# Layer-norm statistics split into per-link steps and interleaved with the other work in the schedule, with double-buffered statistics tensors

A Trainium2 kernel in raw Bass, reviewed for correctness before it was run.

## The reference

~~~python
import numpy as np
import jax
import jax.numpy as jnp
def _softmax(x, axis=-1):
    return jax.nn.softmax(x, axis=axis)
def _gelu(x):
    return jax.nn.gelu(x, approximate=True)
def _silu(x):
    return jax.nn.silu(x)
def _sigmoid(x):
    return jax.nn.sigmoid(x)
def _layernorm(x, axis=-1, eps=1e-05):
    m = jnp.mean(x, axis=axis, keepdims=True)
    v = jnp.var(x, axis=axis, keepdims=True)
    return (x - m) / jnp.sqrt(v + eps)
def _scatter_add(tgt, idx, src, axis=0):
    return tgt.at[idx].add(src)
def _segment_sum(src, seg, n):
    return jax.ops.segment_sum(src, seg, n)
kernel_name = 'mk_hybrid_d1_jaxref_r8_543819'
def setup_inputs(seed: int=0):
    np.random.seed(seed)
    _w = jnp.asarray
    def _L0_attn_a_setup():
        import jax, jax.numpy as jnp
        import numpy as np
        H = 512
        D = H // 4
        key = jax.random.key(seed)
        k1, k2, k3, k4, k5 = jax.random.split(key, 5)
        x = jax.random.normal(k1, (4, 512, H), dtype=jnp.float32)
        s_in = 1.0 / np.sqrt(H)
        Wqkv = jax.random.normal(k2, (H, 3 * D), dtype=jnp.float32) * s_in
        bqkv = jax.random.normal(k3, (3 * D,), dtype=jnp.float32) * 0.01
        Wo = jax.random.normal(k4, (D, H), dtype=jnp.float32) * (1.0 / np.sqrt(D))
        bo = jax.random.normal(k5, (H,), dtype=jnp.float32) * 0.01
        return {'x': x, 'Wqkv': Wqkv, 'bqkv': bqkv, 'Wo': Wo, 'bo': bo}
    _L0_attn_a_in = _L0_attn_a_setup()
    def _L0_attn_b_setup():
        import jax, jax.numpy as jnp
        import numpy as np
        B, S, D = (2, 256, 512)
        H = 32
        HD = D // H
        THETA = 10000.0
        def _rope_cos_sin(seq_len, head_dim, theta=THETA):
            inv = 1.0 / theta ** (np.arange(0, head_dim, 2)[:head_dim // 2].astype(np.float32) / head_dim)
            t = np.arange(seq_len)
            f = np.outer(t, inv).astype(np.float32)
            return (jnp.asarray(np.cos(f)), jnp.asarray(np.sin(f)))
        def _apply_rotary(x, cos, sin):
            xr = x.astype(jnp.float32).reshape(*x.shape[:-1], HD // 2, 2)
            x0, x1 = (xr[..., 0], xr[..., 1])
            c = cos[None, :, None, :]
            s = sin[None, :, None, :]
            o0 = x0 * c - x1 * s
            o1 = x0 * s + x1 * c
            return jnp.stack((o0, o1), axis=-1).reshape(*x.shape[:-1], HD)
        key = jax.random.key(seed)
        ks = jax.random.split(key, 5)
        std = 0.02
        return {'x': jax.random.normal(ks[0], (B, S, D), dtype=jnp.float32), 'wq': jax.random.normal(ks[1], (D, D), dtype=jnp.float32) * std, 'wk': jax.random.normal(ks[2], (D, D), dtype=jnp.float32) * std, 'wv': jax.random.normal(ks[3], (D, D), dtype=jnp.float32) * std, 'wo': jax.random.normal(ks[4], (D, D), dtype=jnp.float32) * std}
    _L0_attn_b_in = _L0_attn_b_setup()
    def _L0_ffn_setup():
        import jax, jax.numpy as jnp
        import numpy as np
        NIBBLE_MASK = 15
        def _dequant_weight(qweight, scale, zero):
            q = qweight.astype(jnp.int32)
            low = q & NIBBLE_MASK
            high = q >> 4 & NIBBLE_MASK
            OC = q.shape[0]
            w_int = jnp.stack([high, low], axis=-1).reshape(OC, -1)
            return (w_int.astype(scale.dtype) - zero) * scale
        key = jax.random.key(seed)
        k1, k2, k3, k4, k5 = jax.random.split(key, 5)
        B, S, IC, OC = (4, 512, 512, 512)
        inp = {'input': jax.random.normal(k1, (B, S, IC), dtype=jnp.float32), 'qweight': jax.random.randint(k2, (OC, IC // 2), 0, 32, dtype=jnp.int32), 'scale': jax.random.uniform(k3, (OC, 1), dtype=jnp.float32, minval=0.01, maxval=0.05), 'zero': jax.random.uniform(k4, (OC, 1), dtype=jnp.float32, minval=0.0, maxval=15.0), 'bias': jax.random.normal(k5, (OC,), dtype=jnp.float32)}
        return inp
    _L0_ffn_in = _L0_ffn_setup()
    _d = {'L0_attn_a_x': _L0_attn_a_in['x'], 'L0_attn_a_Wqkv': _L0_attn_a_in['Wqkv'], 'L0_attn_a_bqkv': _L0_attn_a_in['bqkv'], 'L0_attn_a_Wo': _L0_attn_a_in['Wo'], 'L0_attn_a_bo': _L0_attn_a_in['bo'], 'L0_attn_b_wq': _L0_attn_b_in['wq'], 'L0_attn_b_wk': _L0_attn_b_in['wk'], 'L0_attn_b_wv': _L0_attn_b_in['wv'], 'L0_attn_b_wo': _L0_attn_b_in['wo'], 'L0_ffn_qweight': _L0_ffn_in['qweight'], 'L0_ffn_scale': _L0_ffn_in['scale'], 'L0_ffn_zero': _L0_ffn_in['zero'], 'L0_ffn_bias': _L0_ffn_in['bias']}
    _x0 = _d['L0_attn_a_x']
    _d['L0_attn_a_x'] = jax.random.normal(jax.random.fold_in(jax.random.key(seed), 1), (4, 256, 512), dtype=_x0.dtype)
    del _x0
    return _d
def reference(L0_attn_a_x, L0_attn_a_Wqkv, L0_attn_a_bqkv, L0_attn_a_Wo, L0_attn_a_bo, L0_attn_b_wq, L0_attn_b_wk, L0_attn_b_wv, L0_attn_b_wo, L0_ffn_qweight, L0_ffn_scale, L0_ffn_zero, L0_ffn_bias):
    def _L0_attn_a_ref(x, Wqkv, bqkv, Wo, bo):
        import jax, jax.numpy as jnp
        import numpy as np
        H = 512
        D = H // 4
        B, S, C = x.shape
        d = C // 4
        qkv = jnp.einsum('bsc,cf->bsf', x, Wqkv) + bqkv
        qkv = qkv.reshape(B, S, 3, d)
        q, k, v = (qkv[:, :, 0], qkv[:, :, 1], qkv[:, :, 2])
        scale = 1.0 / jnp.sqrt(jnp.float32(d)).astype(x.dtype)
        attn = jnp.einsum('bqd,bkd->bqk', q, k) * scale
        attn = jax.nn.softmax(attn, axis=-1)
        out = jnp.einsum('bqk,bkd->bqd', attn, v)
        return jnp.einsum('bqd,dc->bqc', out, Wo) + bo
    def _L0_attn_b_ref(x, wq, wk, wv, wo):
        import jax, jax.numpy as jnp
        import numpy as np
        B, S, D = (2, 256, 512)
        H = 32
        HD = D // H
        THETA = 10000.0
        def _rope_cos_sin(seq_len, head_dim, theta=THETA):
            inv = 1.0 / theta ** (np.arange(0, head_dim, 2)[:head_dim // 2].astype(np.float32) / head_dim)
            t = np.arange(seq_len)
            f = np.outer(t, inv).astype(np.float32)
            return (jnp.asarray(np.cos(f)), jnp.asarray(np.sin(f)))
        def _apply_rotary(x, cos, sin):
            xr = x.astype(jnp.float32).reshape(*x.shape[:-1], HD // 2, 2)
            x0, x1 = (xr[..., 0], xr[..., 1])
            c = cos[None, :, None, :]
            s = sin[None, :, None, :]
            o0 = x0 * c - x1 * s
            o1 = x0 * s + x1 * c
            return jnp.stack((o0, o1), axis=-1).reshape(*x.shape[:-1], HD)
        b, s, d = x.shape
        q = (x @ wq).reshape(b, s, H, HD)
        k = (x @ wk).reshape(b, s, H, HD)
        v = (x @ wv).reshape(b, s, H, HD)
        cos, sin = _rope_cos_sin(s, HD)
        q = _apply_rotary(q, cos, sin)
        k = _apply_rotary(k, cos, sin)
        scale = 1.0 / jnp.sqrt(jnp.float32(HD))
        scores = jnp.einsum('bqhd,bkhd->bhqk', q, k) * scale
        causal = jnp.tril(jnp.ones((s, s), dtype=bool))
        scores = jnp.where(causal[None, None], scores, jnp.finfo(scores.dtype).min)
        probs = jax.nn.softmax(scores, axis=-1)
        out = jnp.einsum('bhqk,bkhd->bqhd', probs, v).reshape(b, s, d)
        return out @ wo
    def _L0_ffn_ref(input, qweight, scale, zero, bias):
        import jax, jax.numpy as jnp
        import numpy as np
        NIBBLE_MASK = 15
        def _dequant_weight(qweight, scale, zero):
            q = qweight.astype(jnp.int32)
            low = q & NIBBLE_MASK
            high = q >> 4 & NIBBLE_MASK
            OC = q.shape[0]
            w_int = jnp.stack([high, low], axis=-1).reshape(OC, -1)
            return (w_int.astype(scale.dtype) - zero) * scale
        weight = _dequant_weight(qweight, scale, zero).astype(input.dtype)
        out = jnp.einsum('bsi,oi->bso', input, weight) + bias
        return out
    x = L0_attn_a_x
    x = x + _L0_attn_a_ref(_layernorm(x, axis=-1), L0_attn_a_Wqkv, L0_attn_a_bqkv, L0_attn_a_Wo, L0_attn_a_bo)
    x = x + _L0_ffn_ref(_layernorm(x, axis=-1), L0_ffn_qweight, L0_ffn_scale, L0_ffn_zero, L0_ffn_bias)
    x = x + _L0_attn_b_ref(_layernorm(x, axis=-1), L0_attn_b_wq, L0_attn_b_wk, L0_attn_b_wv, L0_attn_b_wo)
    x = x + _L0_ffn_ref(_layernorm(x, axis=-1), L0_ffn_qweight, L0_ffn_scale, L0_ffn_zero, L0_ffn_bias)
    return x
_drawn_inputs = setup_inputs
def setup_inputs(seed=0):
    import zlib
    import numpy as np
    out = dict(_drawn_inputs(seed))
    spreads = {}
    factors = {'L0_attn_a_bqkv': 7.945,
     'L0_attn_a_bo': 6.715,
     'L0_attn_b_wq': 8.0,
     'L0_attn_b_wk': 8.0,
     'L0_attn_b_wv': 3.114,
     'L0_attn_b_wo': 3.146,
     'L0_ffn_zero': 8.0}
    for name, (base, spread) in spreads.items():
        noise = np.random.default_rng([zlib.crc32(name.encode()), seed]).standard_normal(out[name].shape)
        drawn = base * np.exp(spread * noise) if base else spread * noise
        out[name] = jnp.asarray(drawn.astype(out[name].dtype))
    for name, factor in factors.items():
        out[name] = (out[name] * factor).astype(out[name].dtype)
    return out
~~~

## The kernel before

This version passed the check below.

Parts that the change does not touch are left out, as marked.

~~~python
from contextlib import ExitStack
import numpy as np
import concourse.bass as bass
from concourse import mybir
F32 = mybir.dt.float32
F32R = mybir.dt.float32r
BF16 = mybir.dt.bfloat16
I32 = mybir.dt.int32
ALU = mybir.AluOpType
ACT = mybir.ActivationFunctionType
AX = mybir.AxisListType.X
P = 128
B, S, C = 4, 256, 512
NT = S // P
KT = C // P
DA = C // 4
H, HD = 32, 16
THETA = 10000.0
EPS = 1e-5
UH = P // HD
NU = B * KT
GH = 4
NG = UH // GH
Q_PARTS = (0, 0, 0, 1, 1, 2)
K_PARTS = (0, 1, 2, 0, 1, 0)
KROWS = HD * len(Q_PARTS)
SROWS = KROWS + 2
QK_SLOTS = 4
V_SLOTS = 3
MASKED = -1.0e30
RSQRT_MAGIC = float(0x5F3759DF - (1 << 30) - (1 << 22))
BANKS = 8
BANK = 512
def rope_tables():
    inv = 1.0 / THETA ** (np.arange(0, HD, 2)[:HD // 2].astype(np.float32) / HD)
    f = np.outer(np.arange(S), inv).astype(np.float32)
    pair = (np.arange(P) % HD) // 2
    sign = np.where(np.arange(P) % 2 == 0, -1.0, 1.0).astype(np.float32)
    cos = np.cos(f).T[pair]
    sin = np.sin(f).T[pair] * sign[:, None]
    return np.ascontiguousarray(np.stack([cos, sin], 1).astype(np.float32))
def schedule():
    chain = [("LN", 1), ("T", 1), ("QKV",), ("SA",), ("SM",), ("ET",), ("OA",), ("WA",), ("LN", 2), None,
             ("T", 2), ("F", 2, 0), ("F", 2, 1)]
    beside = {0: [("LN", 1, 1), ("WQ",), ("DQ",)], 2: [("WT", 0)], 3: [("WT", 1)], 4: [("WT", 2)], 5: [("WT", 3)],
              6: [("WB", 0)], 7: [("WB", 1)], 8: [("WB", 2)],
              13: [("LN", 3, 0)], 15: [("T", 3, 0), ("PROJ", 0)], 16: [("PROJ", 1), ("P1", 0)],
              17: [("VP", 0), ("P2", 0), ("P1", 1)], 18: [("P3", 0), ("PROJ", 2), ("P2", 1), ("LN", 3, 1)]}
    steps = []
    for turn in range(len(chain) + 2 * (B - 1)):
        for b in range(B):
            k = turn - 2 * b
            if 0 <= k < len(chain) and chain[k]:
                st = chain[k]
# ... lines 55 to 90 left out
        if b and k == 2:
            steps += [("LN", 4, b - 1)]
        if b and k == 3:
            steps += [("F", 4, b - 1, 1)]
        if k == 3 and b + 2 < B:
            steps += [("LN", 3, b + 2)]
        steps += [("PV", i, 0)]
        if i + 2 < NU:
            steps += [("S", i + 2, 1)]
        if nxt:
            steps += [("P1", i + 4)]
    last = B - 1
    return steps + [("PV", NU - 1, 1), ("NRM", NU - 1), ("DT", last), ("WO", last, 0), ("WO", last, 1),
                    ("LN", 4, last), ("T", 4, last), ("F", 4, last, 0), ("F", 4, last, 1)]
JOBS = {"WT": 1, "T": 2, "QKV": 2, "SA": 1, "ET": 1, "OA": 1, "WA": NT, "F": 1, "PROJ": 1, "VP": 1, "MT": 1,
        "PV": 1, "NRM": 1, "DT": 2, "WO": 1}
def xn_slot(s, b):
    return (b % 2, b % 2, 1, 0)[s - 1]
def hybrid_block_kernel(nc, x, Wqkv, bqkv, Wo, bo, wq, wk, wv, wo, qweight, scale, zero, bias, rope, out):
    steps = schedule()
    count, nth = {}, {}
    for st in steps:
        nth[st] = count.get(st[0], 0)
        count[st[0]] = nth[st] + 1
    bank_of, before, owner, turn, scores_on = {}, {}, [None] * BANKS, 0, False
    taken_by_scores = []
    for st in steps:
# ... lines 118 to 121 left out
        for job in jobs:
            turn += 1
            bank = 6 + turn % 2 if scores_on else turn % BANKS
            bank_of[job], before[job], owner[bank] = bank, owner[bank], job
    def job_count(job):
        if job[0] == "VA":
            return nth[("SA", job[1])] + 1
        return nth[job[:-1]] * JOBS[job[0]] + job[-1] + 1
    xt_slot, xt_before, xn_before, holder, xn_holder = {}, {}, {}, {}, {}
    for st in steps:
        if st[0] == "T":
            s, b = st[1:]
            slot = (b % 2, b % 2, 2, 0)[s - 1]
            xt_slot[st], xt_before[st] = slot, holder.get(slot)
            holder[slot] = {1: ("QKV", b, 1), 2: ("F", 2, b, 1, 0), 3: ("VP", 2 * b + 1, 0), 4: ("F", 4, b, 1, 0)}[s]
        if st[0] == "LN":
            s, b = st[1:]
            slot = xn_slot(s, b)
            xn_before[st] = xn_holder.get(slot)
            xn_holder[slot] = ("T", s, b, 1)
    def last_reader(job):
        return ("PROJ", job[1] * 2 + 1, 0) if job and job[0] == "VP" else job
    with ExitStack() as ctx:
        def sb(name, shape, dt, where=ctx):
            return where.enter_context(nc.sbuf_tensor(name, shape, dt))
        def sem(name):
            return ctx.enter_context(nc.semaphore(name))
        psum = ctx.enter_context(nc.psum_tensor("psum", [P, BANKS * BANK], F32))
        def bank(k, n=1):
            return psum[:, k * BANK:(k + n) * BANK]
        X = sb("X", [P, B, NT, C], F32)
# ... lines 153 to 155 left out
        row_sum = sb("row_sum", [P, 2, B, NT], F32)
        prod = sb("prod", [P, C], F32)
        wb_hi = sb("wb_hi", [P, 3, KT, C], F32R)
        wb_lo = sb("wb_lo", [P, 3, KT, C], F32R)
        wo_sb = sb("wo_sb", [P, KT, C], F32)
        XN = sb("XN", [P, 3, NT, C], F32)
        XT_hi = sb("XT_hi", [P, 3, KT, S], F32R)
        XT_lo = sb("XT_lo", [P, 3, KT, S], F32R)
        bias_f = sb("bias_f", [P, C], F32)
        ident = sb("ident", [P, P], F32)
        ident_h = sb("ident_h", [P, P], BF16)
        tri = sb("tri", [P, P], BF16)
        stats = sb("stats", [P, NT, 6], F32)
        mv = sb("mv", [P, NT, 2], F32)
        mhalf_var = sb("mhalf_var", [P, NT], F32)
        rstd = sb("rstd", [P, NT], F32)
        newton = sb("newton", [P, NT], F32)
        offset = sb("offset", [P, NT], F32)
        early = ExitStack()
        wqkv_hi = sb("wqkv_hi", [P, KT, 3 * DA], F32R, early)
        wqkv_lo = sb("wqkv_lo", [P, KT, 3 * DA], F32R, early)
        wo1 = sb("wo1", [P, C], F32, early)
        bias_o = sb("bias_o", [P, C], F32, early)
        bqkv_c = sb("bqkv_c", [P, 3], F32, early)
        stage = sb("stage", [P, 2, KT * C], F32, early)
        q_int = sb("q_int", [P, KT, C // 2], I32, early)
        zero_r = sb("zero_r", [P, C], F32, early)
        qkT = sb("qkT", [P, 2, 2, S], F32, early)
        vT = sb("vT", [P, 2, S], F32, early)
        va = sb("va", [P, 2, NT, DA], F32, early)
        EA = sb("EA", [P, 2, NT, S], F32, early)
# ... lines 187 to 192 left out
        QS = sb("QS", [P, QK_SLOTS, UH, S], BF16)
        KS = sb("KS", [P, QK_SLOTS, UH, S], BF16)
        E = sb("E", [P, 2, GH * 3 * P], F32)
        V = sb("V", [P, V_SLOTS, NT, 2 * UH, 2 * HD], F32)
        parts = sb("parts", [P, 2, 3, 2 * S], BF16)
        SH = sb("SH", [P, 2, 2 * S], F32)
        CC = sb("CC", [P, 2, 2 * S], F32)
        OU = sb("OU", [P, 2, NG, S], F32)
        OT = sb("OT", [P, KT, S], F32)
        table = sb("table", [P, 2, S], F32)
        nmax = sb("nmax", [P, 2, NT, UH], F32)
        mrow = sb("mrow", [UH, 2, 2, S], BF16)
        inv_o = sb("inv_o", [P, NG * NT * GH], F32)
        scratch = nc.dram_tensor("qk_parts", (2, 3, 2, P, S), BF16, kind="Internal").ap()
        made = {k: sem(f"made_{k}") for k in [*JOBS, "VA", "S", "ST"]}
        x_loaded = [sem(f"x_loaded{b}") for b in range(B)]
        wqkv_loaded, small_loaded, q_loaded = sem("wqkv_loaded"), sem("small_loaded"), sem("q_loaded")
        wo1_loaded, wo_loaded, table_loaded = sem("wo1_loaded"), sem("wo_loaded"), sem("table_loaded")
        staged = [sem(f"staged{m}") for m in range(3)]
        consts_ready, consts_cleared = sem("consts_ready"), sem("consts_cleared")
        ones_ready = sem("ones_ready")
        wqkv_hi_ready, wqkv_lo_ready = sem("wqkv_hi_ready"), sem("wqkv_lo_ready")
        wf_ready, unpacked, stats_ready, row_shifted = sem("wf_ready"), sem("unpacked"), sem("stats_ready"), sem("row_shifted")
        wb_hi_ready, wb_lo_ready = sem("wb_hi_ready"), sem("wb_lo_ready")
        xn_ready, bias_added = sem("xn_ready"), sem("bias_added")
        xh_ready, xl_ready = sem("xh_ready"), sem("xl_ready")
        qkv_ready, va_ready, nmax_a_ready = sem("qkv_ready"), sem("va_ready"), sem("nmax_a_ready")
        ea_ready, ea_normed, et_ready, oa_ready = sem("ea_ready"), sem("ea_normed"), sem("et_ready"), sem("oa_ready")
        resid_a, resid_f, resid_o = sem("resid_a"), sem("resid_f"), sem("resid_o")
        rope_parts, roped = sem("rope_parts"), sem("roped")
        part1_ready, rest1_ready, part2_ready, part3_ready = sem("part1"), sem("rest1"), sem("part2"), sem("part3")
        v_ready, max_ready, m1_ready, m2_ready = sem("v_ready"), sem("max_ready"), sem("m1_ready"), sem("m2_ready")
        exp_ready, masked, ou_ready, o_ready, ot_ready = (sem("exp_ready"), sem("masked"), sem("ou_ready"),
                                                         sem("o_ready"), sem("ot_ready"))
        parts_stored = [sem(f"parts_stored{i}") for i in range(2)]
        qk_loaded = [sem(f"qk_loaded{i}") for i in range(QK_SLOTS)]
# ... lines 229 to 231 left out
        released = {"WT": wf_ready, "T": xl_ready, "QKV": qkv_ready, "VA": va_ready, "SA": ea_ready,
                    "ET": et_ready, "OA": oa_ready, "WA": resid_a, "F": resid_f, "PROJ": rope_parts,
                    "VP": v_ready, "MT": m2_ready, "PV": ou_ready, "NRM": o_ready, "DT": ot_ready,
                    "WO": resid_o}
        def wait_job(eng, job):
            eng.wait_ge(made[job[0]], job_count(job))
        def early_over(eng):
            eng.wait_ge(resid_a, B * NT)
            eng.wait_ge(wb_lo_ready, 3)
            eng.wait_ge(wf_ready, KT)
        bqkv_v = bqkv.rearrange("(j p) -> p j", p=P)
        x_v = x.rearrange("b (t p) n -> b p t n", p=P)
        out_v = out.rearrange("b (t p) n -> b p t n", p=P)
        def rows(w):
            return w.rearrange("(k p) n -> p k n", p=P)
        def staging(m):
            return stage[:, m % 2, :].rearrange("p (k n) -> p k n", k=KT)
        block = ctx.enter_context(nc.Block())
        @block.sync
        def _(sp):
            sp.dma_start(X[:, 0], x_v[0]).then_inc(x_loaded[0], 16)
            sp.dma_start(stage[:, 0, 0:KT * 3 * DA].rearrange("p (k n) -> p k n", k=KT),
                         rows(Wqkv)).then_inc(wqkv_loaded, 16)
            sp.dma_start(X[:, 1], x_v[1]).then_inc(x_loaded[1], 16)
            sp.dma_start(bqkv_c[:], bqkv_v, allow_slow_non_contiguous=True).then_inc(small_loaded, 16)
            sp.dma_start(scale_r[:], scale.rearrange("n a -> (n a)").partition_broadcast(P)).then_inc(small_loaded, 16)
            sp.dma_start(zero_r[:], zero.rearrange("n a -> (n a)").partition_broadcast(P)).then_inc(small_loaded, 16)
            sp.dma_start(bias_o[:], bo.partition_broadcast(P)).then_inc(small_loaded, 16)
            sp.dma_start(bias_f[:], bias.partition_broadcast(P)).then_inc(small_loaded, 16)
            sp.dma_start(q_int[:], rows(qweight)).then_inc(q_loaded, 16)
            sp.dma_start(wo1[:], Wo).then_inc(wo1_loaded, 16)
            sp.dma_start(X[:, 2], x_v[2]).then_inc(x_loaded[2], 16)
            sp.dma_start(X[:, 3], x_v[3]).then_inc(x_loaded[3], 16)
            sp.dma_start(wo_sb[:], rows(wo)).then_inc(wo_loaded, 16)
            for m, w in enumerate((wq, wk, wv)):
                if m == 0:
                    sp.wait_ge(unpacked, 1)
                elif m == 1:
                    sp.wait_ge(made["WT"], KT)
                else:
                    sp.wait_ge(wb_lo_ready, 1)
# ... lines 273 to 275 left out
            for st in steps:
                if st[0] == "P3":
                    u = st[1]
                    sp.wait_ge(part3_ready, u + 1)
                    if u >= 2:
                        sp.wait_ge(qk_loaded[(u - 2) % QK_SLOTS], 16 * 2 * len(Q_PARTS) * ((u - 2) // QK_SLOTS + 1))
                    sp.dma_start(scratch[u % 2].rearrange("c a d t -> d (c a) t"),
                                 parts[:, u % 2].rearrange("p c (a t) -> p (c a) t", a=2)
                                 ).then_inc(parts_stored[u % 2], 16)
                    sp.wait_ge(parts_stored[u % 2], 16 * (u // 2 + 1))
                    if u >= QK_SLOTS:
                        sp.wait_ge(made["ST"], nth[("ST", u - QK_SLOTS, NG - 1)] + 1)
                    for a, (stack, which) in enumerate(((QS, Q_PARTS), (KS, K_PARTS))):
                        for row, c in enumerate(which):
# ... lines 290 to 299 left out
                if st[0] == "F" and st[1] == 4:
                    b, t = st[2:]
                    sp.wait_ge(resid_f, nth[st] + 1)
                    sp.dma_start(out_v[b][:, t], X[:, b, t]).then_inc(out_done, 16)
            sp.wait_ge(out_done, 16 * B * NT)
        @block.gpsimd
        def _(pool):
            links = [0]
            def link(ins):
                links[0] += 1
                ins.then_inc(pool_link, 1)
                pool.wait_ge(pool_link, links[0])
            nc.gpsimd.memset(ident[:], 0.0).then_inc(consts_cleared, 1)
            nc.gpsimd.memset(ident_h[:], 0.0).then_inc(consts_cleared, 1)
            nc.gpsimd.memset(tri[:], 0.0).then_inc(consts_cleared, 1)
            pool.wait_ge(consts_cleared, 3)
            for m in (ident, ident_h):
                nc.gpsimd.affine_select(out=m[:], in_=m[:], compare_op=ALU.not_equal, fill=1.0, base=0,
                                        pattern=[[-1, P]], channel_multiplier=1).then_inc(consts_ready, 1)
            nc.gpsimd.affine_select(out=tri[:], in_=tri[:], compare_op=ALU.is_ge, fill=MASKED, base=0,
                                    pattern=[[-1, P]], channel_multiplier=1).then_inc(consts_ready, 1)
            late, biases = False, 0
            for st in steps:
                if st[0] == "LN" and st[1] != 3:
                    biases += NT
                    s, b = st[1:]
                    pool.wait_ge(xn_ready, nth[st] + 1)
                    if s == 1 and b == 0:
                        pool.wait_ge(small_loaded, 16 * 5)
                    for t in range(NT):
                        nc.gpsimd.tensor_tensor(X[:, b, t], X[:, b, t], (bias_o if s == 1 else bias_f)[:], ALU.add
                                                ).then_inc(bias_added, 1)
                if st[0] == "WB":
                    m = st[1]
                    pool.wait_ge(staged[m], 16)
                    pool.wait_ge(wb_hi_ready, m + 1)
                    nc.gpsimd.tensor_tensor(wb_lo[:, m], staging(m), wb_hi[:, m].bitcast(F32), ALU.subtract
                                            ).then_inc(wb_lo_ready, 1)
                if st[0] == "PROJ":
# ... lines 339 to 349 left out
                    link(nc.gpsimd.tensor_tensor(sh, sh, table[:, 1:2, :].to_broadcast((P, 2, S)), ALU.mult))
                    nc.gpsimd.tensor_tensor(SH[:, u % 2], SH[:, u % 2], CC[:, u % 2], ALU.add).then_inc(roped, 1)
                if st[0] == "P1":
                    u = st[1]
# ... lines 354 to 366 left out
        def _(act):
            late = False
            def copy(out_, in_):
                return nc.scalar.activation(out_, in_, ACT.Copy)
            for st in steps:
                k = st[0]
                if k == "WQ":
                    act.wait_ge(wqkv_loaded, 16)
                    copy(wqkv_hi[:].rearrange("p k n -> p (k n)"), stage[:, 0, 0:KT * 3 * DA]
                         ).then_inc(wqkv_hi_ready, 1)
                elif k == "WB":
                    m = st[1]
                    act.wait_ge(staged[m], 16)
                    copy(wb_hi[:, m], staging(m)).then_inc(wb_hi_ready, 1)
                elif k == "WT":
                    wait_job(act, (*st, 0))
                    copy(wf[:, st[1]], bank(bank_of[(*st, 0)])).then_inc(wf_ready, 1)
                elif k == "LN":
                    s, b = st[1:]
                    act.wait_ge(stats_ready, nth[st] + 1)
                    if xn_before[st]:
                        wait_job(act, xn_before[st])
                    for t in range(NT):
                        more = {"accum_out": row_sum[:, s // 2 - 1, b, t:t + 1]} if s in (2, 4) else {}
                        last = nc.scalar.activation(XN[:, xn_slot(s, b), t], X[:, b, t], ACT.Identity,
                                                    bias=offset[:, t:t + 1], scale=rstd[:, t:t + 1], **more)
                    last.then_inc(xn_ready, 1)
                elif k == "T":
                    slot = xt_slot[st]
                    for j in range(2):
                        wait_job(act, (*st, j))
                        if j == 0 and xt_before[st]:
                            wait_job(act, last_reader(xt_before[st]))
                        copy(XT_hi[:, slot, 2 * j:2 * j + 2].rearrange("p k n -> p (k n)"),
                             bank(bank_of[(*st, j)])).then_inc(xh_ready, 1)
                elif k == "QKV":
                    b = st[1]
                    wait_job(act, (*st, 0))
# ... lines 405 to 415 left out
                    nc.scalar.activation(vT[:, b % 2], bank(bank_of[(*st, 1)])[:, 0:S], ACT.Identity,
                                         bias=bqkv_c[:, 2:3]).then_inc(qkv_ready, 1)
                elif k == "SA":
                    b = st[1]
# ... lines 420 to 460 left out
                elif k == "VP":
# ... lines 462 to 465 left out
                    if v >= V_SLOTS:
                        wait_job(act, ("PV", 2 * (v - V_SLOTS) + 1, NG - 1, 0))
                    copy(V[:, v % V_SLOTS, :, :, 0:HD],
                         bank(bank_of[(*st, 0)]).rearrange("p (t h d) -> p t h d", t=NT, d=HD)).then_inc(v_ready, 1)
# ... lines 470 to 475 left out
                elif k == "ST":
                    n = nth[st]
                    act.wait_ge(made["ST"], n + 1)
                    if n >= 2:
                        wait_job(act, ("PV", *divmod(n - 2, NG), 0))
                    nc.scalar.activation(E[:, n % 2], bank(3, 3), ACT.Exp, scale=float(HD) ** -0.5
                                         ).then_inc(exp_ready, 1)
                elif k == "PV":
                    u, g = st[1:]
                    wait_job(act, (*st, 0))
                    if u >= 2:
                        wait_job(act, ("NRM", u - 2, 0))
                    copy(OU[:, u % 2, g], bank(bank_of[(*st, 0)])[:, 0:S]).then_inc(ou_ready, 1)
                elif k == "DT":
                    b = st[1]
                    for j in range(2):
                        wait_job(act, (*st, j))
                        if b and j == 0:
                            wait_job(act, ("WO", b - 1, NT - 1, 0))
                        copy(OT[:, 2 * j:2 * j + 2].rearrange("p k n -> p (k n)"), bank(bank_of[(*st, j)])
                             ).then_inc(ot_ready, 1)
        @block.vector
        def _(dve):
            links = [0]
            late = False
            bias_n = {}
            for st in steps:
                if st[0] == "LN" and st[1] != 3:
                    bias_n[st[1:]] = (len(bias_n) + 1) * NT
            def link(ins):
                links[0] += 1
                ins.then_inc(dve_link, 1)
                dve.wait_ge(dve_link, links[0])
            def add_residual(job, b, t, sem_):
                wait_job(dve, job)
                nc.vector.tensor_tensor(X[:, b, t], X[:, b, t], bank(bank_of[job]), ALU.add).then_inc(sem_, 1)
            for st in steps:
                k = st[0]
                if k == "WQ":
                    dve.wait_ge(wqkv_loaded, 16)
                    dve.wait_ge(wqkv_hi_ready, 1)
                    nc.vector.tensor_tensor(wqkv_lo[:].rearrange("p k n -> p (k n)"), stage[:, 0, 0:KT * 3 * DA],
                                            wqkv_hi[:].bitcast(F32).rearrange("p k n -> p (k n)"), ALU.subtract
                                            ).then_inc(wqkv_lo_ready, 1)
                elif k == "DQ":
                    dve.wait_ge(q_loaded, 16)
                    dve.wait_ge(wqkv_lo_ready, 1)
                    w_int = stage[:, 0, :].bitcast(I32).rearrange("p (k n) -> p k n", k=KT)
                    w = stage[:, 0, :].bitcast(I32).rearrange("p (j i e) -> p j i e", j=KT, e=2)
                    nc.vector.tensor_scalar(w[:, :, :, 0], q_int[:], 4, 15, ALU.logical_shift_right, ALU.bitwise_and)
                    link(nc.vector.tensor_scalar(w[:, :, :, 1], q_int[:], 15, None, ALU.bitwise_and))
                    nc.vector.tensor_copy(staging(1), w_int).then_inc(unpacked, 1)
                    dve.wait_ge(small_loaded, 16 * 5)
                    link(nc.vector.scalar_tensor_tensor(shift_r[:], zero_r[:], -1.0, scale_r[:], ALU.mult, ALU.mult))
                elif k == "LN":
                    s, b = st[1:]
                    slot = xn_slot(s, b)
                    if s == 1:
                        dve.wait_ge(x_loaded[b], 16)
                    elif s == 2:
                        dve.wait_ge(resid_a, (b + 1) * NT)
                    elif s == 3:
                        dve.wait_ge(resid_f, nth[("F", 2, b, NT - 1)] + 1)
                    else:
                        dve.wait_ge(resid_o, (b + 1) * NT)
                    if nth[st]:
                        dve.wait_ge(xn_ready, nth[st])
                    nc.vector.bn_stats(stats[:, 0], X[:, b, 0])
                    link(nc.vector.bn_stats(stats[:, 1], X[:, b, 1]))
                    nc.vector.bn_aggr(mv[:, 0], stats[:, 0])
                    link(nc.vector.bn_aggr(mv[:, 1], stats[:, 1]))
                    link(nc.vector.tensor_scalar(mhalf_var[:], mv[:, :, 1], EPS, -0.5, ALU.add, ALU.mult))
                    link(nc.vector.tensor_scalar(rstd[:].bitcast(I32), mhalf_var[:].bitcast(I32), -0.5, RSQRT_MAGIC,
                                                 ALU.mult, ALU.add))
                    for _ in range(3):
                        for t in range(NT):
                            last = nc.vector.scalar_tensor_tensor(newton[:, t:t + 1], rstd[:, t:t + 1],
                                                                  mhalf_var[:, t:t + 1], rstd[:, t:t + 1],
                                                                  ALU.mult, ALU.mult)
                        link(last)
                        link(nc.vector.scalar_tensor_tensor(rstd[:], newton[:], 1.5, rstd[:], ALU.add, ALU.mult))
                    nc.vector.scalar_tensor_tensor(offset[:], mv[:, :, 0], -1.0, rstd[:], ALU.mult, ALU.mult
                                                   ).then_inc(stats_ready, 1)
                elif k == "T":
                    slot = xt_slot[st]
                    for j in range(2):
                        dve.wait_ge(xh_ready, nth[st] * 2 + j + 1)
                        if j == 0 and xt_before[st]:
                            wait_job(dve, last_reader(xt_before[st]))
                        nc.vector.tensor_tensor(XT_lo[:, slot, 2 * j:2 * j + 2].rearrange("p k n -> p (k n)"),
                                                bank(bank_of[(*st, j)]),
                                                XT_hi[:, slot, 2 * j:2 * j + 2].bitcast(F32).rearrange("p k n -> p (k n)"),
                                                ALU.subtract).then_inc(xl_ready, 1)
                elif k == "SA":
                    b = st[1]
# ... lines 571 to 590 left out
                elif k == "F":
                    sn, b, t = st[1:]
                    dve.wait_ge(bias_added, bias_n[(sn, b)])
                    nc.vector.scalar_tensor_tensor(X[:, b, t], shift_r[:], row_sum[:, sn // 2 - 1, b, t:t + 1],
                                                   X[:, b, t], ALU.mult, ALU.add).then_inc(row_shifted, 1)
                    if nth[st]:
                        dve.wait_ge(resid_f, nth[st])
                    wait_job(dve, (*st, 0))
                    link(nc.vector.tensor_tensor(prod[:], bank(bank_of[(*st, 0)]), scale_r[:], ALU.mult))
                    dve.wait_ge(row_shifted, nth[st] + 1)
                    nc.vector.tensor_tensor(X[:, b, t], X[:, b, t], prod[:], ALU.add).then_inc(resid_f, 1)
                elif k == "WO":
                    add_residual((*st, 0), st[1], st[2], resid_o)
# ... lines 604 to 624 left out
                elif k == "S":
                    u, g = st[1:]
                    dve.wait_ge(made["S"], nth[st] + 1)
                    if g == 0 and u >= 2:
                        wait_job(dve, ("MT", u - 2, 0))
# ... lines 630 to 639 left out
                elif k == "NRM":
# ... lines 641 to 646 left out
                    if m == 0 and b:
                        wait_job(dve, ("DT", b - 1, 1))
                    for t in range(NT):
                        o = XN[:, 2, t, m * P:(m + 1) * P].rearrange("p (g h d) -> p g h d", g=NG, h=GH)
# ... lines 651 to 655 left out
        def _(pe):
            def take(job):
                if before[job]:
                    pe.wait_ge(released[before[job][0]], job_count(before[job]))
                return bank(bank_of[job])
            def three_pass(out_, stat, mov, first, last):
                nc.tensor.matmul(out_, stat[0], mov[1], start=first, stop=False)
                nc.tensor.matmul(out_, stat[1], mov[0], start=False, stop=False)
                return nc.tensor.matmul(out_, stat[0], mov[0], start=False, stop=last)
            scores_on = False
            for st in steps:
                k = st[0]
                if k == "WT":
                    if st[1] == 0:
                        pe.wait_ge(unpacked, 1)
                        pe.wait_ge(consts_ready, 3)
                    ps = take((*st, 0))
                    for j in range(KT):
                        last = nc.tensor.transpose(ps[:, j * P:(j + 1) * P],
                                                   staging(1)[:, j, st[1] * P:(st[1] + 1) * P], ident[:])
                    last.then_inc(made[k], 1)
                elif k == "T":
                    s, b = st[1:]
                    slot = xn_slot(s, b)
                    if nth[st] == 0:
                        pe.wait_ge(consts_ready, 3)
                    pe.wait_ge(xn_ready, nth[("LN", s, b)] + 1)
                    for j in range(2):
                        ps = take((*st, j))
                        for kk in range(2):
                            for t in range(NT):
                                c = (2 * j + kk) * P
                                last = nc.tensor.transpose(ps[:, kk * S + t * P:kk * S + (t + 1) * P],
                                                           XN[:, slot, t, c:c + P], ident[:])
                        last.then_inc(made[k], 1)
                elif k == "QKV":
                    b = st[1]
                    pe.wait_ge(xl_ready, (nth[("T", 1, b)] + 1) * 2)
                    pe.wait_ge(xh_ready, (nth[("T", 1, b)] + 1) * 2)
                    pe.wait_ge(wqkv_lo_ready, 1)
                    for j, blocks in enumerate(((0, 1), (2,))):
                        ps = take((*st, j))
                        for i, m in enumerate(blocks):
                            for kt in range(KT):
                                last = three_pass(ps[:, i * S:(i + 1) * S],
                                                  [w[:, kt, m * DA:(m + 1) * DA] for w in (wqkv_hi, wqkv_lo)],
                                                  [xt[:, b % 2, kt] for xt in (XT_hi, XT_lo)],
                                                  kt == 0, kt == KT - 1)
                        last.then_inc(made[k], 1)
                elif k == "SA":
                    b = st[1]
                    pe.wait_ge(qkv_ready, 2 * (b + 1))
                    ps = take((*st, 0))
                    for t in range(NT):
                        last = nc.tensor.matmul(ps[:, t * S:(t + 1) * S], qkT[:, b % 2, 0, t * P:(t + 1) * P],
                                                qkT[:, b % 2, 1], start=True, stop=True)
                    last.then_inc(made[k], 1)
                    ps = take(("VA", b, 0))
                    for t in range(NT):
                        last = nc.tensor.transpose(ps[:, t * DA:(t + 1) * DA], vT[:, b % 2, t * P:(t + 1) * P], ident[:])
                    last.then_inc(made["VA"], 1)
                elif k == "ET":
                    b = st[1]
                    pe.wait_ge(ea_normed, b + 1)
                    ps = take((*st, 0))
                    for kt in range(NT):
                        for t in range(NT):
                            last = nc.tensor.transpose(ps[:, kt * S + t * P:kt * S + (t + 1) * P],
                                                       EA[:, b % 2, t, kt * P:(kt + 1) * P], ident[:])
                    last.then_inc(made[k], 1)
                elif k == "OA":
                    b = st[1]
# ... lines 728 to 730 left out
                    for kt in range(NT):
                        last = nc.tensor.matmul(ps[:, 0:S], va[:, b % 2, kt], ETs[:, b % 2, kt],
                                                start=kt == 0, stop=kt == NT - 1)
                    last.then_inc(made[k], 1)
                elif k == "WA":
                    b = st[1]
# ... lines 737 to 739 left out
                    for t in range(NT):
                        ps = take((*st, t))
                        nc.tensor.matmul(ps, OTa[:, b % 2, t * P:(t + 1) * P], wo1[:], start=True, stop=True
                                         ).then_inc(made[k], 1)
                elif k == "F":
                    s, b, t = st[1:]
# ... lines 746 to 751 left out
                    for kt in range(KT):
                        tok = slice(t * P, (t + 1) * P)
                        nc.tensor.matmul(ps, XT_lo[:, slot, kt, tok], wf[:, kt], start=kt == 0, stop=False)
                        last = nc.tensor.matmul(ps, XT_hi[:, slot, kt, tok], wf[:, kt], start=False,
                                                stop=kt == KT - 1)
                    last.then_inc(made[k], 1)
                elif k == "PROJ":
                    u = st[1]
# ... lines 760 to 766 left out
                    for a in range(2):
                        for kt in range(KT):
                            last = three_pass(ps[:, a * S:(a + 1) * S],
                                              [w[:, a, kt, m * P:(m + 1) * P] for w in (wb_hi, wb_lo)],
                                              [xt[:, 2, kt] for xt in (XT_hi, XT_lo)], kt == 0, kt == KT - 1)
                    last.then_inc(made[k], 1)
                elif k == "VP":
                    m = st[1] % 2
                    ps = take((*st, 0))
                    for t in range(NT):
                        for kt in range(KT):
                            last = three_pass(ps[:, t * S:(t + 1) * S],
                                              [xt[:, 2, kt, t * P:(t + 1) * P] for xt in (XT_hi, XT_lo)],
                                              [w[:, 2, kt, m * S:(m + 1) * S] for w in (wb_hi, wb_lo)],
                                              kt == 0, kt == KT - 1)
                    last.then_inc(made[k], 1)
                elif k == "S":
                    u, g = st[1:]
                    slot = u % QK_SLOTS
                    pe.wait_ge(qk_loaded[slot], 16 * 2 * len(Q_PARTS) * (u // QK_SLOTS + 1))
                    if not scores_on:
                        scores_on = True
# ... lines 789 to 799 left out
                    for j in range(GH):
# ... lines 801 to 803 left out
                        last = nc.tensor.matmul(bank(1, 2)[:, j * S:(j + 1) * S], QS[0:KROWS, slot, h, P:S],
                                                KS[0:KROWS, slot, h, :], start=False, stop=True, skip_group_check=True)
                    last.then_inc(made[k], 1)
                elif k == "MT":
                    u = st[1]
                    pe.wait_ge(max_ready, nth[("S", u, NG - 1)] + 1)
                    ps = take((*st, 0))
                    for t in range(NT):
                        last = nc.tensor.transpose(ps[0:UH, t * P:(t + 1) * P], nmax[:, u % 2, t], ident[:])
                    last.then_inc(made[k], 1)
                elif k == "ST":
                    u, g = st[1:]
# ... lines 816 to 822 left out
                    for j in range(GH):
# ... lines 824 to 826 left out
                        last = nc.tensor.matmul(bank(5)[:, j * P:(j + 1) * P], KS[0:SROWS, slot, h, P:S],
                                                QS[0:SROWS, slot, h, P:S], start=True, stop=True)
                    last.then_inc(made[k], 1)
                elif k == "PV":
                    u, g = st[1:]
# ... lines 832 to 835 left out
                    for kt in range(NT):
                        for j in range(GH):
                            v = V[:, (u // 2) % V_SLOTS, kt, (u % 2) * UH + g * GH + j]
                            at = j * S if kt == 0 else GH * S + j * P
                            last = nc.tensor.matmul(ps[j * 32:(j + 1) * 32, kt * P:S], v,
                                                    E[:, n % 2, at:at + S - kt * P],
                                                    start=kt == 0, stop=kt == NT - 1, skip_group_check=True)
                    last.then_inc(made[k], 1)
                elif k == "NRM":
                    u = st[1]
# ... lines 846 to 873 left out
_INS = ["L0_attn_a_x", "L0_attn_a_Wqkv", "L0_attn_a_bqkv", "L0_attn_a_Wo", "L0_attn_a_bo", "L0_attn_b_wq",
        "L0_attn_b_wk", "L0_attn_b_wv", "L0_attn_b_wo", "L0_ffn_qweight", "L0_ffn_scale", "L0_ffn_zero",
        "L0_ffn_bias"]
def kernel(**inputs):
# ... lines 878 to 882 left out
    args = [nc.dram_tensor(n, a.shape, mybir.dt.from_np(a.dtype), kind="ExternalInput").ap()
            for n, a in arrays.items()]
    out = nc.dram_tensor("out", (B, S, C), F32, kind="ExternalOutput").ap()
# ... lines 886 to 889 left out
~~~

## The change

The layer-norm statistics are a chain of eleven small dependent links of Vector instructions, and the engine used to stand at a semaphore wait between each of them. The change cuts every `LN` step into eleven `STAT` links and one `NORM` step. `woven` places one link after each other step, so that the wait for the previous link is covered by useful work. Two chains may be open at once, so the statistics tensors get two slots, and a chain is completed at the latest just before the transpose that reads its result.

~~~diff
--- before.py
+++ after.py
@@ -28,8 +28,11 @@
 QK_SLOTS = 4
 V_SLOTS = 3
 MASKED = -1.0e30
 RSQRT_MAGIC = float(0x5F3759DF - (1 << 30) - (1 << 22))
+NEWTON = 3
+STAT_LINKS = 5 + 2 * NEWTON
+STAT_SLOTS = 2
 BANKS = 8
 BANK = 512
 def rope_tables():
     inv = 1.0 / THETA ** (np.arange(0, HD, 2)[:HD // 2].astype(np.float32) / HD)
@@ -38,8 +41,26 @@
     sign = np.where(np.arange(P) % 2 == 0, -1.0, 1.0).astype(np.float32)
     cos = np.cos(f).T[pair]
     sin = np.sin(f).T[pair] * sign[:, None]
     return np.ascontiguousarray(np.stack([cos, sin], 1).astype(np.float32))
+def woven(steps):
+    out, chains = [], []
+    for st in steps:
+        if st[0] == "LN":
+            chains.append([("STAT", *st[1:], p) for p in range(STAT_LINKS)] + [("NORM", *st[1:])])
+            if len(chains) > STAT_SLOTS:
+                out += chains.pop(0)
+        else:
+            for c in [c for c in chains if st[0] == "T" and c[-1][1:] == st[1:]]:
+                for other in chains[:chains.index(c)]:
+                    out += other
+                out += c
+                chains = chains[chains.index(c) + 1:]
+            out.append(st)
+        for c in chains:
+            out.append(c.pop(0))
+        chains = [c for c in chains if c]
+    return out
 def schedule():
     chain = [("LN", 1), ("T", 1), ("QKV",), ("SA",), ("SM",), ("ET",), ("OA",), ("WA",), ("LN", 2), None,
              ("T", 2), ("F", 2, 0), ("F", 2, 1)]
     beside = {0: [("LN", 1, 1), ("WQ",), ("DQ",)], 2: [("WT", 0)], 3: [("WT", 1)], 4: [("WT", 2)], 5: [("WT", 3)],
@@ -99,10 +120,10 @@
             steps += [("S", i + 2, 1)]
         if nxt:
             steps += [("P1", i + 4)]
     last = B - 1
-    return steps + [("PV", NU - 1, 1), ("NRM", NU - 1), ("DT", last), ("WO", last, 0), ("WO", last, 1),
-                    ("LN", 4, last), ("T", 4, last), ("F", 4, last, 0), ("F", 4, last, 1)]
+    return woven(steps + [("PV", NU - 1, 1), ("NRM", NU - 1), ("DT", last), ("WO", last, 0), ("WO", last, 1),
+                    ("LN", 4, last), ("T", 4, last), ("F", 4, last, 0), ("F", 4, last, 1)])
 JOBS = {"WT": 1, "T": 2, "QKV": 2, "SA": 1, "ET": 1, "OA": 1, "WA": NT, "F": 1, "PROJ": 1, "VP": 1, "MT": 1,
         "PV": 1, "NRM": 1, "DT": 2, "WO": 1}
 def xn_slot(s, b):
     return (b % 2, b % 2, 1, 0)[s - 1]
@@ -133,9 +154,9 @@
             s, b = st[1:]
             slot = (b % 2, b % 2, 2, 0)[s - 1]
             xt_slot[st], xt_before[st] = slot, holder.get(slot)
             holder[slot] = {1: ("QKV", b, 1), 2: ("F", 2, b, 1, 0), 3: ("VP", 2 * b + 1, 0), 4: ("F", 4, b, 1, 0)}[s]
-        if st[0] == "LN":
+        if st[0] == "NORM":
             s, b = st[1:]
             slot = xn_slot(s, b)
             xn_before[st] = xn_holder.get(slot)
             xn_holder[slot] = ("T", s, b, 1)
@@ -164,14 +185,14 @@
         bias_f = sb("bias_f", [P, C], F32)
         ident = sb("ident", [P, P], F32)
         ident_h = sb("ident_h", [P, P], BF16)
         tri = sb("tri", [P, P], BF16)
-        stats = sb("stats", [P, NT, 6], F32)
-        mv = sb("mv", [P, NT, 2], F32)
-        mhalf_var = sb("mhalf_var", [P, NT], F32)
-        rstd = sb("rstd", [P, NT], F32)
-        newton = sb("newton", [P, NT], F32)
-        offset = sb("offset", [P, NT], F32)
+        stats = sb("stats", [P, STAT_SLOTS, NT, 6], F32)
+        mv = sb("mv", [P, STAT_SLOTS, NT, 2], F32)
+        mhalf_var = sb("mhalf_var", [P, STAT_SLOTS, NT], F32)
+        rstd = sb("rstd", [P, STAT_SLOTS, NT], F32)
+        newton = sb("newton", [P, STAT_SLOTS, NT], F32)
+        offset = sb("offset", [P, STAT_SLOTS, NT], F32)
         early = ExitStack()
         wqkv_hi = sb("wqkv_hi", [P, KT, 3 * DA], F32R, early)
         wqkv_lo = sb("wqkv_lo", [P, KT, 3 * DA], F32R, early)
         wo1 = sb("wo1", [P, C], F32, early)
@@ -212,8 +233,9 @@
         consts_ready, consts_cleared = sem("consts_ready"), sem("consts_cleared")
         ones_ready = sem("ones_ready")
         wqkv_hi_ready, wqkv_lo_ready = sem("wqkv_hi_ready"), sem("wqkv_lo_ready")
         wf_ready, unpacked, stats_ready, row_shifted = sem("wf_ready"), sem("unpacked"), sem("stats_ready"), sem("row_shifted")
+        stat_link = sem("stat_link")
         wb_hi_ready, wb_lo_ready = sem("wb_hi_ready"), sem("wb_lo_ready")
         xn_ready, bias_added = sem("xn_ready"), sem("bias_added")
         xh_ready, xl_ready = sem("xh_ready"), sem("xl_ready")
         qkv_ready, va_ready, nmax_a_ready = sem("qkv_ready"), sem("va_ready"), sem("nmax_a_ready")
@@ -319,9 +341,9 @@
             nc.gpsimd.affine_select(out=tri[:], in_=tri[:], compare_op=ALU.is_ge, fill=MASKED, base=0,
                                     pattern=[[-1, P]], channel_multiplier=1).then_inc(consts_ready, 1)
             late, biases = False, 0
             for st in steps:
-                if st[0] == "LN" and st[1] != 3:
+                if st[0] == "NORM" and st[1] != 3:
                     biases += NT
                     s, b = st[1:]
                     pool.wait_ge(xn_ready, nth[st] + 1)
                     if s == 1 and b == 0:
@@ -380,17 +402,18 @@
                     copy(wb_hi[:, m], staging(m)).then_inc(wb_hi_ready, 1)
                 elif k == "WT":
                     wait_job(act, (*st, 0))
                     copy(wf[:, st[1]], bank(bank_of[(*st, 0)])).then_inc(wf_ready, 1)
-                elif k == "LN":
+                elif k == "NORM":
                     s, b = st[1:]
+                    sl = nth[st] % STAT_SLOTS
                     act.wait_ge(stats_ready, nth[st] + 1)
                     if xn_before[st]:
                         wait_job(act, xn_before[st])
                     for t in range(NT):
                         more = {"accum_out": row_sum[:, s // 2 - 1, b, t:t + 1]} if s in (2, 4) else {}
                         last = nc.scalar.activation(XN[:, xn_slot(s, b), t], X[:, b, t], ACT.Identity,
-                                                    bias=offset[:, t:t + 1], scale=rstd[:, t:t + 1], **more)
+                                                    bias=offset[:, sl, t:t + 1], scale=rstd[:, sl, t:t + 1], **more)
                     last.then_inc(xn_ready, 1)
                 elif k == "T":
                     slot = xt_slot[st]
                     for j in range(2):
@@ -498,10 +521,11 @@
         def _(dve):
             links = [0]
             late = False
             bias_n = {}
+            stat_links = {"made": 0}
             for st in steps:
-                if st[0] == "LN" and st[1] != 3:
+                if st[0] == "NORM" and st[1] != 3:
                     bias_n[st[1:]] = (len(bias_n) + 1) * NT
             def link(ins):
                 links[0] += 1
                 ins.then_inc(dve_link, 1)
@@ -526,37 +550,50 @@
                     link(nc.vector.tensor_scalar(w[:, :, :, 1], q_int[:], 15, None, ALU.bitwise_and))
                     nc.vector.tensor_copy(staging(1), w_int).then_inc(unpacked, 1)
                     dve.wait_ge(small_loaded, 16 * 5)
                     link(nc.vector.scalar_tensor_tensor(shift_r[:], zero_r[:], -1.0, scale_r[:], ALU.mult, ALU.mult))
-                elif k == "LN":
-                    s, b = st[1:]
-                    slot = xn_slot(s, b)
-                    if s == 1:
-                        dve.wait_ge(x_loaded[b], 16)
-                    elif s == 2:
-                        dve.wait_ge(resid_a, (b + 1) * NT)
-                    elif s == 3:
-                        dve.wait_ge(resid_f, nth[("F", 2, b, NT - 1)] + 1)
+                elif k == "STAT":
+                    sn, b, p = st[1:]
+                    n = nth[("NORM", sn, b)]
+                    sl = n % STAT_SLOTS
+                    y, v, w = rstd[:, sl], mhalf_var[:, sl], newton[:, sl]
+                    if p == 0:
+                        if sn == 1:
+                            dve.wait_ge(x_loaded[b], 16)
+                        elif sn == 2:
+                            dve.wait_ge(resid_a, (b + 1) * NT)
+                        elif sn == 3:
+                            dve.wait_ge(resid_f, nth[("F", 2, b, NT - 1)] + 1)
+                        else:
+                            dve.wait_ge(resid_o, (b + 1) * NT)
+                        if n >= STAT_SLOTS:
+                            dve.wait_ge(xn_ready, n - STAT_SLOTS + 1)
+                        for t in range(NT):
+                            last = nc.vector.bn_stats(stats[:, sl, t], X[:, b, t])
                     else:
-                        dve.wait_ge(resid_o, (b + 1) * NT)
-                    if nth[st]:
-                        dve.wait_ge(xn_ready, nth[st])
-                    nc.vector.bn_stats(stats[:, 0], X[:, b, 0])
-                    link(nc.vector.bn_stats(stats[:, 1], X[:, b, 1]))
-                    nc.vector.bn_aggr(mv[:, 0], stats[:, 0])
-                    link(nc.vector.bn_aggr(mv[:, 1], stats[:, 1]))
-                    link(nc.vector.tensor_scalar(mhalf_var[:], mv[:, :, 1], EPS, -0.5, ALU.add, ALU.mult))
-                    link(nc.vector.tensor_scalar(rstd[:].bitcast(I32), mhalf_var[:].bitcast(I32), -0.5, RSQRT_MAGIC,
-                                                 ALU.mult, ALU.add))
-                    for _ in range(3):
+                        dve.wait_ge(stat_link, stat_links[(sn, b)])
+                    if p == 1:
                         for t in range(NT):
-                            last = nc.vector.scalar_tensor_tensor(newton[:, t:t + 1], rstd[:, t:t + 1],
-                                                                  mhalf_var[:, t:t + 1], rstd[:, t:t + 1],
-                                                                  ALU.mult, ALU.mult)
-                        link(last)
-                        link(nc.vector.scalar_tensor_tensor(rstd[:], newton[:], 1.5, rstd[:], ALU.add, ALU.mult))
-                    nc.vector.scalar_tensor_tensor(offset[:], mv[:, :, 0], -1.0, rstd[:], ALU.mult, ALU.mult
-                                                   ).then_inc(stats_ready, 1)
+                            last = nc.vector.bn_aggr(mv[:, sl, t], stats[:, sl, t])
+                    elif p == 2:
+                        last = nc.vector.tensor_scalar(v, mv[:, sl, :, 1], EPS, -0.5, ALU.add, ALU.mult)
+                    elif p == 3:
+                        last = nc.vector.tensor_scalar(y.bitcast(I32), v.bitcast(I32), -0.5, RSQRT_MAGIC,
+                                                       ALU.mult, ALU.add)
+                    elif p == STAT_LINKS - 1:
+                        last = nc.vector.scalar_tensor_tensor(offset[:, sl], mv[:, sl, :, 0], -1.0, y,
+                                                              ALU.mult, ALU.mult)
+                    elif p >= 4 and p % 2 == 0:
+                        for t in range(NT):
+                            last = nc.vector.scalar_tensor_tensor(w[:, t:t + 1], y[:, t:t + 1], v[:, t:t + 1],
+                                                                  y[:, t:t + 1], ALU.mult, ALU.mult)
+                    elif p >= 4:
+                        last = nc.vector.scalar_tensor_tensor(y, w, 1.5, y, ALU.add, ALU.mult)
+                    if p == STAT_LINKS - 1:
+                        last.then_inc(stats_ready, 1)
+                    else:
+                        stat_links[(sn, b)] = stat_links["made"] = stat_links["made"] + 1
+                        last.then_inc(stat_link, 1)
                 elif k == "T":
                     slot = xt_slot[st]
                     for j in range(2):
                         dve.wait_ge(xh_ready, nth[st] * 2 + j + 1)
@@ -678,9 +715,9 @@
                     s, b = st[1:]
                     slot = xn_slot(s, b)
                     if nth[st] == 0:
                         pe.wait_ge(consts_ready, 3)
-                    pe.wait_ge(xn_ready, nth[("LN", s, b)] + 1)
+                    pe.wait_ge(xn_ready, nth[("NORM", s, b)] + 1)
                     for j in range(2):
                         ps = take((*st, j))
                         for kk in range(2):
                             for t in range(NT):
~~~

## The check

The check is the build for the chip, then a run in the instruction-level simulator with its race detector on. The run must end, and the outputs must be finite and agree with the reference within bounds. The ways it can end:

A. it passes
B. a data race: two accesses to the same memory (SBUF, PSUM or DRAM) that nothing orders, a PSUM bank conflict among them
C. a semaphore race: a wait that different increments can meet, or an increment or clear that is not ordered with a wait and can change what the wait sees
D. deadlock or hang: instructions wait on each other for ever, whether the build finds the cycle, the simulator stops, or the run times out
E. NaN or inf turns up in an output or on the way
F. wrong values: finite, but they differ from the reference by more than the check allows
G. a read of memory that was never written or still holds another tile's data, or an access out of bounds
H. the build refuses the kernel: no space, an operand or instruction that the hardware rules do not allow, or a check of the builder such as low-precision accumulation
I. the chip stops the program with an error

## The review, before the run

**Chain order (`woven`).** Open chains are kept first-in, first-out, and each advances one item per step. An older chain is therefore always ahead of a younger one, even for two adjacent `LN` steps. Both forced completions, `out += chains.pop(0)` and the flush at `T`, emit older chains first. So the order of `p == 10` links equals the order of `NORM` steps, and `act.wait_ge(stats_ready, nth[st] + 1)` is met by the right increment. Every `LN` has a later `T` with the same `(s, b)`, so no chain is left over at the end.

**Slot reuse.** Chain n uses slot n % 2. Chain n+2 opens only after chain n has been emitted whole, because a third open chain forces the oldest out. Link 0 waits `xn_ready >= n - 1`, meaning NORM 0 to n-2 are complete. That covers ACT's reads of `offset` and `rstd`. Through `stats_ready` it also covers the Vector engine's last uses of `stats`, `mv`, `mhalf_var` and `newton`. Two open chains touch disjoint columns.

**Links within a chain.** `STAT_LINKS` is 5 + 2·3 = 11. Links 0 to 3 are bn_stats, bn_aggr, mhalf_var and the magic seed. Links 4 to 9 are three Newton pairs, and link 10 is the offset. Link 10 is even, but `elif p == STAT_LINKS - 1` is tested before `p % 2 == 0`. Each link p ≥ 1 waits for the count stored at its own predecessor. All `stat_link` increments come from the Vector engine in program order, so an increment by the other chain cannot stand in for an earlier one. The two-instruction links increment on the second instruction only, as the old `link(last)` did. Link 10 waits for link 9, so `stats_ready` publishes `rstd` as well.

**X and its in-place bias.** The pool add waits `xn_ready >= nth[st] + 1`, which follows both the Vector reads and the ACT reads. `F` waits `bias_n`, built in the same `NORM` order as the pool's increments. For s = 3 there is no bias; `WO` reaches X only through the transpose, projection and score path that starts at that `NORM`.

**XN slots and forward waits.** Moving `NORM` later could close a cycle, so this is the place that deserves the least trust. `NORM(2,3)` uses XN slot 1, whose previous holder is `T(3,0)`. In the old list `LN(2,3)` was at turn 14 and `T(3,0)` at turn 15, so ACT waited on a later step. In the new list chain (2,3) has issued only a link or two when `T(3,0)` is reached, and its `NORM` is flushed at `T(2,3)` in turn 16, so the wait now points backwards. The other visible holders already lie earlier: `T(2,1)` for (3,0), `T(2,0)` for (2,2), `T(2,3)` for (3,1). Everything that needs a `NORM` (its `T`, the bias add, `WA` or `F`, link 0 of chain n+2) comes after it in the list.

**Removed ordering.** The old full wait on `xn_ready` at each `LN` is weaker now. The visible consumers of X, `prod`, `row_sum` and XT carry their own waits (`resid_f`, `bias_added`, `xh_ready`).

**PSUM.** `STAT` and `NORM` own no jobs, and the other steps keep their relative order, so bank assignment does not move.

**Early and late memory.** `bias_o` lives in the early region. `early_over` waits for all `resid_a`, which follow every s = 1 bias add.

**Space.** The statistics grow from 96 to 192 bytes per partition. Summing the late layout, and taking the three hidden tensors to be `wf`, `scale_r` and `shift_r`, gives about 212,416 bytes. The Trainium skill's SBUF page puts usable space near 208 KiB, which is 212,992 bytes. It is tight but fits.

**Shapes and numerics.** `mv[:, sl, :, 1]`, `y.bitcast(I32)` and `offset[:, sl, t:t + 1]` give the same shapes as before, and the arithmetic is identical. One semaphore is added to roughly eighty.

Remaining doubt: an omitted line that still looks up `("LN", …)`, or that leaned on the old drain.

A 88%, B 3%, C 1%, D 3%, E 0.5%, F 1.5%, G 0.5%, H 2%, I 0.5%.

Forecast: A

## The result

The version passed the check.

## Why

The pass rests on the places below. No earlier try or run with a part left out is shown, so each is argued from the code.

**Third chain.** `woven` appends the new chain and tests `if len(chains) > STAT_SLOTS:` before the loop `out.append(c.pop(0))` runs. Link 0 of chain n therefore follows the `NORM` of chain n-2 in the list. Its wait `dve.wait_ge(xn_ready, n - STAT_SLOTS + 1)` asks for n-1 increments, which are the `NORM`s 0 to n-2.

With the test after the loop, link 0 of a third open chain n could stand in the Vector queue ahead of link 10 of chain n-2. The Vector engine would then stop at link 0 for an `xn_ready` that ACT can give only after that later link 10. In a schedule that opens a third chain, that is a deadlock (not run).

**Slot reuse.** The same wait protects the columns `[:, sl]`. ACT reads `offset[:, sl, t:t + 1]` and `rstd[:, sl, t:t + 1]`, and its second activation raises `xn_ready`. ACT itself waited for `stats_ready`, so the chain's last Vector use is covered too. A wait target one lower would by itself not cover ACT's reads of that slot (not run).

**Links.** The VectorE page of the Trainium skill reports that a dependent instruction on the same engine can read stale data without a semaphore. Here every link p ≥ 1 waits at `dve.wait_ge(stat_link, stat_links[(sn, b)])`. The stored value is the global count taken when that chain's previous link was issued.

All increments of `stat_link` come from one in-order engine, so reaching that count includes the predecessor. A count kept per chain, such as waiting for `p`, could be met by the other chain's increments and would leave the dependency open (not run).

The dispatch also depends on order. Link 10 is even, and `elif p == STAT_LINKS - 1` comes before the even Newton branch. The reverse order would run a fourth product, never write `offset`, and still signal `stats_ready` (not run).

**Counters by list position.** Chains advance first-in, first-out, and both forced completions emit older chains first. The order of the final links is thus the order of the `NORM` steps. The waits on `stats_ready`, `xn_ready` and `bias_added` all use that order, through `nth` and `bias_n`. Had `T` completed only its own chain, a younger `NORM` could precede an older one, and `nth`, which is counted over the woven list, would give slots in an order other than that in which the chains opened (not run).

**XN slot 1.** In the visible schedule `LN(3,0)` is at turn 13, `LN(2,3)` at 14, `T(3,0)` at 15 and `T(2,3)` at 16. By the visible lines, chain (2,3) has issued links 0 and 1 when `T(3,0)` is emitted, and its `NORM` is completed at `T(2,3)`. The wait on `("T", 3, 0, 1)` therefore points backwards.

**Space.** The statistics grow from 96 to 192 bytes per partition. The build accepted the layout. The review's total of 212,416 bytes matches the visible tensors plus its three assumed ones.

The evidence does not settle what the omitted lines contribute, among them most of the score pipeline and part of `schedule`. It also shows no time, so whether the weaving saves any is not run.

## On a chip

No chip run or timing is shown, so whether the interleaving hides the link waits on hardware is open. The integer seed `y.bitcast(I32)` still goes through a Vector ALU that the Trainium skill's VectorE page calls fp32 internally and exact only below 2^24; the change leaves that arithmetic as it was, and it is followed by three Newton steps in the code.

## The review in hindsight

The forecast was right. The deciding step was the one on chain order: "both forced completions ... emit older chains first", which ties the order of final links to the order of `NORM` steps, so every count indexed by `nth` keeps its meaning.

Close behind it was slot reuse, where the review turned `n - STAT_SLOTS + 1` into "NORM 0 to n-2" and saw that a third chain forces the oldest out before link 0 is emitted. That closed both the overwrite and the deadlock.

It named the `XN` slot waits as the least trusted place and worked out the one visible case, (2,3) against `T(3,0)`, where a wait had pointed forward. It also checked that link 10 is caught before the even branch.

Its remaining doubt, an omitted line that still looked up `("LN", …)` or leaned on the old drain, could not be closed from the visible text. The pass shows that nothing of that kind fails this check.

## What to carry to other kernels

When a dependent chain is cut into links and woven through other work, check that a slot's new user stands in the list after the old user's final step, or its wait can block the very engine that must satisfy it. Check that a semaphore shared by several open chains is waited on at a global count recorded per chain, and that chains finish in the order the downstream counters assume. A same-engine dependency on the Vector engine still needs a wait that covers it or an explicit drain. When a step moves later in the list, work out again every wait that was keyed to its old place.
